# A change to a kernel

A Trainium2 kernel in raw Bass. Each change is traced through the code before it is run; then its result is given, and at the end why.

## The inputs

From the reference program:

~~~python
kernel_name = 'mk_gps_d1_gnn_r8_762b44'
~~~

The reference program's inputs, by name, type and shape:

~~~text
x: float32 [6250, 256]
src: int32 [100000]
dst: int32 [100000]
L0_gnn_fc1_w: float32 [256, 256]
L0_gnn_attn_l1: float32 [8, 32]
L0_gnn_attn_r1: float32 [8, 32]
L0_gnn_bias1: float32 [256]
L0_gnn_fc2_w: float32 [256, 256]
L0_gnn_attn_l2: float32 [1, 256]
L0_gnn_attn_r2: float32 [1, 256]
L0_gnn_bias2: float32 [256]
L0_gnn_wb0: float32 [256, 256]
L0_gnn_bb0: float32 [256]
L0_gnn_wb1: float32 [256, 512]
L0_gnn_bb1: float32 [256]
L0_mix_w_qkv: float32 [256, 768]
L0_mix_b_qkv: float32 [768]
L0_mix_norm_g: float32 [256]
L0_mix_norm_b: float32 [256]
L0_mix_w_fc1: float32 [256, 768]
L0_mix_b_fc1: float32 [768]
L0_mix_w_fc2: float32 [768, 256]
L0_mix_b_fc2: float32 [256]
L0_ffn_gate_w: float32 [256, 8]
L0_ffn_gate_b: float32 [8]
L0_ffn_w1: float32 [8, 256, 1024]
L0_ffn_b1: float32 [8, 1024]
L0_ffn_w2: float32 [8, 1024, 256]
L0_ffn_b2: float32 [8, 256]
~~~

## The kernel

This version passes the check below. Parts that the changes do not touch are left out, as marked.

~~~python
from contextlib import ExitStack
import concourse.bass as bass
from concourse import mybir
# ... lines 4 to 9 stand in the diff
P = 128
N, D = 6250, 256
NODES_T = 125
NT = N // NODES_T
E = 100000
ET = -(-E // P)
ROWS = 112
RT = 7
ET_PAD = ROWS * RT
# ... lines 19 to 25 stand in the diff
H1, D1 = 8, 32
BIG = 1e30
PAD_DST = 1000000
EPS = 1e-5
HIDDEN = 3 * D
# ... lines 31 to 34 left out
assert NODES_T * NT == N and ET + NT - 1 <= BATCHES * GROUP and ET < ET_PAD and CAP <= SLOTS and BATCHES % UNROLL == 0
class Memory:
    pass
class Chain:
    def __init__(self, eng, sem, turn=0, per_turn=0, base=0):
        self.eng, self.sem, self.turn, self.per_turn, self.base, self.n = eng, sem, turn, per_turn, base, 0
    def done(self, ins):
        ins.then_inc(self.sem, 1)
        self.n += 1
        return self.n
    def wait(self, n=None):
        n = self.n if n is None else n
        self.eng.wait_ge(self.sem, self.turn * self.per_turn + (self.base + n))
# ... lines 48 to 57 left out
def build_steps(nc, m):
    with ExitStack() as scope:
        ei = sb(nc, scope, "ei", [ROWS, RT, ROW_E], I32)
# ... lines 61 to 70 left out
        edge_i = sb(nc, scope, "edge_i", [P, RT], I32)
        node_t = sb(nc, scope, "node_t", [P, RT])
        node_i = sb(nc, scope, "node_i", [P, RT], I32)
# ... lines 74 to 91 left out
        stored = m.sem("step_tables_stored")
        turned = m.sem("steps_turned")
        copied = m.sem("steps_copied")
        own = m.sem("steps_dve")
# ... lines 96 to 98 left out
        with nc.Block() as block:
            @block.gpsimd
            def _(pool):
# ... lines 102 to 106 left out
                pool.affine_select(out=m.ident[:, :], in_=m.ident[:, :], compare_op=ALU.not_equal, fill=1.0,
# ... lines 108 to 126 left out
            def _(sp):
# ... lines 128 to 140 left out
                rest = E - (E // P) * P
                row = E // P - (RT - 1) * ROWS
                sp.dma_start(ei[0:1, 0, P + 1:ROW_E], m.dst[0:WIN - 1].rearrange("(a b) -> a b", a=1)).then_inc(loaded, 16)
                sp.dma_start(ei[row:row + 1, RT - 1, 0:rest], m.src[E - rest:E].rearrange("(a b) -> a b", a=1)
                             ).then_inc(loaded, 16)
                sp.dma_start(ei[row:row + 1, RT - 1, P:P + 1 + rest],
                             m.dst[E - rest - 1:E].rearrange("(a b) -> a b", a=1)).then_inc(loaded, 16)
                n_loads += 3
                sp.wait_ge(own, 1)
# ... lines 150 to 153 left out
                sp.dma_start(fin_b[:, :], m.last_step.rearrange("(a b) -> a b", a=1).to_broadcast([P, ET_PAD])
                             ).then_inc(fin_moved, 16)
                sp.wait_ge(tiles_known, 1)
                sp.dma_start(m.step_node.rearrange("(c p) -> p c", p=P), node_i[:, :]).then_inc(stored, 16)
                sp.wait_ge(flags_made, 1)
                whole = STEPS // P
                part = STEPS - whole * P
                for k, t in ((None, dl), (0, flag), (1, flag)):
                    there = m.step_dl if k is None else m.step_flags[k]
                    here = t if k is None else t[:, k]
                    sp.dma_start(there[0:whole * P].rearrange("(c p) e -> p c e", p=P),
                                 here[:, 0:whole, :]).then_inc(stored, 16)
                    sp.dma_start(there[whole * P:STEPS], here[0:part, whole, :]).then_inc(stored, 16)
                sp.dma_start(m.step_cont.rearrange("(c p) -> p c", p=P), cont[:, :]).then_inc(stored, 16)
# ... lines 168 to 174 stand in the diff
                me = Chain(dve, own)
                dve.wait_ge(loaded, 16 * n_loads)
                me.done(dve.tensor_copy(ef[:, :, :], ei[:, :, :]))
                me.wait()
                dve.wait_ge(consts, 8)
                me.done(dve.tensor_scalar(last[:, :], ef[:, :, ROW_E - 2], float(N - 1), None, ALU.min))
                me.wait()
                for t in range(RT):
                    me.done(dve.tensor_scalar(junk[0:ROWS, 0:NT - 1], bounds[0:ROWS, :], last[:, t:t + 1], None,
                                              ALU.is_le, ALU.add, accum_out=crossed[:, t:t + 1]))
                    me.wait()
                dve.tensor_tensor(fin[:, :], crossed[:, :], tile_no[:, :], ALU.add).then_inc(fin_ready, 1)
                dve.wait_ge(fin_moved, 32)
                for c in range(RT):
                    me.done(dve.tensor_scalar(junk[:, :], fin_b[:, :], step_no[:, c:c + 1], None,
                                              ALU.is_lt, ALU.add, accum_out=edge_t[:, c:c + 1]))
                    me.wait()
                me.done(dve.tensor_tensor(node_t[:, :], step_no[:, :], edge_t[:, :], ALU.subtract))
# ... lines 193 to 196 left out
                me.done(dve.tensor_scalar(base[:, :], node_t[:, :], float(NODES_T), None, ALU.mult))
# ... lines 198 to 201 left out
                for c in range(RT):
                    me.done(dve.tensor_scalar(dl[:, c, :], rows[:, c, P + 1:ROW_E - 1], base[:, c:c + 1], None,
                                              ALU.subtract))
# ... lines 205 to 209 left out
                me.done(dve.scalar_tensor_tensor(valid[:, :, :], dl[:, :, :], float(NODES_T - 1), ge[:, :, :],
                                                 ALU.is_le, ALU.mult))
                me.wait()
                for k in range(2):
                    me.done(dve.scalar_tensor_tensor(flag[:, k], edge[:, k], -BIG, valid[:, :, :],
                                                     ALU.mult, ALU.mult))
                me.done(dve.tensor_scalar(flag[:, 2], valid[:, :, :], 2 * BIG, -BIG, ALU.mult, ALU.add))
                me.done(dve.tensor_scalar(ge[:, :, 0], edge[:, 0, :, 0], -1.0, 1.0, ALU.mult, ALU.add))
                me.wait()
                me.done(dve.tensor_tensor(ge[:, :, 0], ge[:, :, 0], valid[:, :, 0], ALU.mult))
                me.wait()
                me.done(dve.scalar_tensor_tensor(cont[:, :], dl[:, :, 0], 1.0, ge[:, :, 0], ALU.add, ALU.mult))
                me.wait()
                dve.tensor_scalar(cont[:, :], cont[:, :], -1.0, None, ALU.add).then_inc(flags_made, 1)
                for q in range(3 * RT):
                    c = q // 3
                    w = min(P, STEPS - c * P)
# ... lines 227 to 230 left out
            def _(pe):
# ... lines 232 to 234 left out
                for q in range(3 * RT):
                    c = q // 3
                    w = min(P, STEPS - c * P)
# ... lines 238 to 241 left out
def fold_weights(nc, m):
    with ExitStack() as scope:
# ... lines 244 to 247 left out
        head_of = sb(nc, scope, "head_of", [P, 2, H1])
        mask = sb(nc, scope, "mask", [P, 2, H1])
        spread = sb(nc, scope, "spread", [P, 2, 2 * H1 + 2])
# ... lines 251 to 256 left out
        own = m.sem("weights_dve")
        folded = m.sem("weights_folded")
# ... lines 259 to 270 left out
        with nc.Block() as block:
            @block.sync
            def _(sp):
                nonlocal loads
                def load(to, frm):
                    nonlocal loads
                    sp.dma_start(to, frm).then_inc(loaded, 16)
                    loads += 1
                for k, name in enumerate(["L0_gnn_fc1_w", "L0_gnn_wb0", "L0_gnn_fc2_w"]):
                    load(raw[:, :, k * D:k * D + D], m.io[name].rearrange("(r p) c -> p r c", p=P))
                load(raw[:, :, 3 * D:5 * D], m.io["L0_gnn_wb1"].rearrange("(r p) c -> p r c", p=P))
                load(wqkv[:, :, :], m.io["L0_mix_w_qkv"].rearrange("(r p) c -> p r c", p=P))
                for k, name in enumerate(["L0_gnn_attn_l1", "L0_gnn_attn_r1", "L0_gnn_attn_l2", "L0_gnn_attn_r2"]):
                    load(att[:, :, k], m.io[name].rearrange("h d -> (h d)").rearrange("(r p) -> p r", p=P))
# ... lines 285 to 300 left out
            def _(pe):
# ... lines 302 to 306 left out
                pe.wait_ge(folded, 1)
# ... lines 308 to 312 left out
                ins.then_inc(folded, 1)
            @block.vector
            def _(dve):
# ... lines 316 to 329 left out
                dve.sem_inc(folded, 1)
# ... lines 331 to 333 left out
                dve.wait_ge(folded, 2)
# ... lines 335 to 339 left out
def project_nodes(nc, m):
    with ExitStack() as scope:
# ... lines 342 to 349 left out
        pT = [ps(nc, scope, f"pT{k}") for k in range(2)]
# ... lines 351 to 364 left out
        own = m.sem("proj_dve")
        base_ready = m.sem("proj_base")
        with nc.Block() as block:
# ... lines 368 to 388 left out
            def _(pool):
                pool.memset(xn[:, :, D:D + 1], 1.0).then_inc(base_ready, 1)
                for u in range(2):
                    pool.memset(stage[:, u, 0:H1 * (D1 + 1)], 1.0).then_inc(base_ready, 1)
# ... lines 393 to 396 left out
            def _(dve):
# ... lines 398 to 402 left out
                with nc.vector.Fori(0, NT // 2) as i:
                    me = Chain(dve, own, i, 8)
                    for u in range(2):
# ... lines 406 to 411 left out
                        dve.tensor_scalar(mv[:, 0, 1:2], mv[:, 1, 1:2], EPS, None, ALU.add).then_inc(var_ready, 1)
# ... lines 413 to 450 left out
            def _(act):
                with nc.scalar.Fori(0, NT // 2) as i:
                    for u in range(2):
                        t = i * 2 + u
                        act.wait_ge(xT_done, t + 1)
                        act.copy(xT[:, u].rearrange("p c n -> p (c n)"), pT[u][:, 0:2 * NODES_T]).then_inc(xT_ready, 1)
                        act.wait_ge(proj_done, t + 1)
                        act.copy(stage[:, u, 0:H1 * (D1 + 1)].rearrange("p (h c) -> p h c", h=H1)[:, :, 0:D1],
                                 pA[u][0:NODES_T, 0:D].rearrange("p (h c) -> p h c", h=H1)).then_inc(m.act_own, 1)
                        act.copy(stage[:, u, H1 * (D1 + 1):], pA[u][0:NODES_T, D:D + H1]).then_inc(m.act_own, 1)
                        act.copy(m.er1[:, bass.ds(t, 1), :], pA[u][0:NODES_T, D + H1:D + 2 * H1].rearrange("p (a h) -> p a h", a=1)).then_inc(m.act_own, 1)
                        act.copy(skip[:, u].rearrange("p k d -> p (k d)"), pZ[u][0:NODES_T, :]).then_inc(m.act_own, 1)
# ... lines 463 to 470 left out
def mixer_attention(nc, m):
    with ExitStack() as scope:
# ... lines 473 to 485 left out
        own = m.sem("mix_dve")
# ... lines 487 to 492 left out
        with nc.Block() as block:
# ... lines 494 to 503 left out
            def _(pe):
# ... lines 505 to 507 left out
                pe.wait_ge(own, 1)
# ... lines 509 to 514 left out
                pe.wait_ge(own, 2)
                pe.matmul(pb[3][0:1, 0:D], nrow[:, :], bv, start=False, stop=True).then_inc(pe_done, 1)
                pe.wait_ge(own, 5)
# ... lines 518 to 590 left out
def mixer(nc, m):
    W = 2 * NODES_T
    with ExitStack() as scope:
# ... lines 594 to 621 left out
        own = m.sem("mixer_dve")
# ... lines 623 to 629 left out
        with nc.Block() as block:
            @block.sync
            def _(sp):
                def turn(p, u, i):
                    at = bass.ds(p * W, W)
                    sp.wait_ge(used, p + 1)
                    sp.dma_start(xn[:, u], m.xn_d[at, :].rearrange("(k p) d -> p k d", p=NODES_T)).then_inc(inn[u], 16)
                    sp.dma_start(xT[:, u], m.xT_d[bass.ds(p * 2 * P, 2 * P), :].rearrange("(k p) d -> p k d", p=P)
                                 ).then_inc(inn[u], 16)
                both(nc.sync, turn)
            @block.gpsimd
            def _(pool):
                def turn(p, u, i):
                    pool.wait_ge(var_ready, p + 1)
                    pool.tensor_tensor(rstd[:, :], var[:, :], m.half[0:NODES_T, :].to_broadcast([NODES_T, 2]), ALU.pow).then_inc(rstd_ready, 1)
                both(nc.gpsimd, turn)
            @block.vector
            def _(dve):
# ... lines 648 to 650 left out
                def turn(p, u, i):
                    me = Chain(dve, own, p, 10)
                    dve.wait_ge(xf_done, p + 1)
                    me.done(dve.tensor_tensor(r[:, u].rearrange("p k d -> p (k d)"), xn[:, u].rearrange("p k d -> p (k d)"),
                                              pX[0:NODES_T, :], ALU.add))
# ... lines 656 to 663 left out
                    me.done(dve.tensor_scalar(var[:, :], mv[:, :, 1], EPS, None, ALU.add))
# ... lines 665 to 667 left out
                    for k in range(2):
                        me.done(dve.tensor_scalar(hn[:, k, :], r[:, u, k, :], mv[:, k, 0:1], rstd[:, k:k + 1],
                                                  ALU.subtract, ALU.mult))
# ... lines 671 to 674 left out
                    me.done(dve.tensor_tensor(o[:, u].rearrange("p k d -> p (k d)"), r[:, u].rearrange("p k d -> p (k d)"),
                                              pY[0:NODES_T, :], ALU.add))
# ... lines 677 to 680 left out
                both(nc.vector, turn)
            @block.tensor
            def _(pe):
                def turn(p, u, i):
                    pe.wait_ge(inn[u], 32 * i + 32)
                    for k in range(2):
                        at = pX[0:NODES_T, k * D:k * D + D]
                        for c in range(2):
                            pe.matmul(at, xT[:, u, k, c * NODES_T:(c + 1) * NODES_T], m.wx[:, c, :], start=(c == 0), stop=False)
                        ins = pe.matmul(at, m.ones[0:1, 0:NODES_T], m.brow[:, 3, :], start=False, stop=True)
                    ins.then_inc(xf_done, 1)
                    pe.wait_ge(hn_ready, p + 1)
                    for c in range(2):
                        for k in range(2):
                            ins = pe.transpose(pH[:, c * W + k * NODES_T:c * W + (k + 1) * NODES_T],
                                               hn[:, k, c * P:c * P + P], m.ident[0:NODES_T, 0:NODES_T])
                    ins.then_inc(hT_done, 1)
                    pe.wait_ge(hT_ready, p + 1)
                    for q in range(6):
                        if q >= 4:
                            pe.wait_ge(gelu_done, p * 6 + (q - 3))
                        for c in range(2):
                            ins = pe.matmul(pF[q % 4][:, 0:W], m.wf1[:, c, q * P:q * P + P], hT[:, c, :],
                                            start=(c == 0), stop=(c == 1))
                        ins.then_inc(fc1_done, 1)
                    pe.wait_ge(gelu_done, p * 6 + 6)
                    for k in range(2):
                        at = pY[0:NODES_T, k * D:k * D + D]
                        for q in range(6):
                            pe.matmul(at, gT[:, q, k * NODES_T:(k + 1) * NODES_T], m.wf2[:, q, :], start=(q == 0), stop=False)
                        ins = pe.matmul(at, m.ones[0:1, 0:NODES_T], m.brow[:, 2, :], start=False, stop=True)
                    ins.then_inc(fc2_done, 1)
                both(nc.tensor, turn)
            @block.scalar
            def _(act):
                def turn(p, u, i):
                    act.wait_ge(hT_done, p + 1)
                    act.copy(hT[:, :, :].rearrange("p c n -> p (c n)"), pH[:, 0:2 * W]).then_inc(hT_ready, 1)
                    for q in range(6):
                        act.wait_ge(fc1_done, p * 6 + (q + 1))
                        act.activation(gT[:, q, :], pF[q % 4][:, 0:W], ACT.Gelu, bias=m.b1col[:, q:q + 1]
                                       ).then_inc(gelu_done, 1)
                    act.wait_ge(out_ready, p + 1)
                    act.dma_start(m.mix_d[bass.ds(p * W, W), :].rearrange("(k p) d -> p k d", p=NODES_T), o[:, u]
                                  ).then_inc(sent[u], 16)
                both(nc.scalar, turn)
                act.wait_ge(sent[0], 16 * (pairs - pairs // 2) + 16)
                act.wait_ge(sent[1], 16 * (pairs // 2) + 16)
def convolve(nc, m, name, heads, width, table, er, acc, degree):
    H, C = heads, width + 1
    W = H * C + (1 if degree else 0)
    ROW = H * C + H
    folded = H == 1
    with ExitStack() as scope:
        def t(n, shape, dt=F32):
            return sb(nc, scope, f"{name}_{n}", shape, dt)
        idx = t("idx", [P, UNROLL, GROUP], I32)
# ... lines 738 to 746 stand in the diff
        bw = t("bw", [H, GE])
        carry = t("carry", [H, 1])
        fall = t("fall", [H, 1])
        ln_scale = t("ln_scale", [H, NODES_T])
        scale = t("scale", [NODES_T, H])
        ex = t("ex", [P, GROUP, H])
        wr = t("wr", [P, GROUP, W]) if not folded else None
        pE = ps(nc, scope, f"{name}_pE")
        pT = ps(nc, scope, f"{name}_pT", (P, GE))
# ... lines 756 to 758 left out
        loaded = [s(f"flags_in{u}") for u in range(2)]
        gathered = [s(f"rows_in{u}") for u in range(UNROLL)]
        idx_ready, rows_used, scans_done = s("idx_ready"), s("rows_used"), s("scans_done")
        hotT_ready, er_ready, er_done = s("hotT_ready"), s("er_ready"), s("er_done")
# ... lines 763 to 781 stand in the diff
                    for k in range(2):
# ... lines 783 to 790 stand in the diff
                    pool.wait_ge(rows_used, n + 1)
                    pool.sem_inc(m.hold, 1)
                    pool.tensor_copy(idx[:, u, :], m.idx_all[:, bass.ds(n * GROUP, GROUP)]).then_inc(idx_ready, 1)
                    pool.wait_ge(idx_ready, n + 1)
# ... lines 795 to 798 left out
                            in_offset=bass.IndirectOffsetOnAxis(ap=idx[:, u, k:k + 1].bitcast(U32), axis=0),
                        ).then_inc(gathered[u], 16)
                gather(0, 0)
                turns(nc.gpsimd, lambda b, u, i: gather(b + 1, (u + 1) % UNROLL))
# ... lines 803 to 828 stand in the diff
                def one_hot_edges(me, n, par):
                    if not folded:
                        me.done(dve.tensor_tensor(hot[:, par],
                                                  m.dl_all[:, bass.ds(n * GROUP, GROUP)].rearrange("p (k a) -> p k a", a=1)
                                                  .to_broadcast([P, GROUP, NODES_T]),
                                                  m.iota[:, :].rearrange("p (a n) -> p a n", a=1)
                                                  .to_broadcast([P, GROUP, NODES_T]), ALU.is_equal))
                def edge_logits(me, n, q, fill):
                    dve.wait_ge(er_done, n + 1)
# ... lines 838 to 868 stand in the diff
                            ins = dve.tensor_scalar(hot[:, 0, k, :], m.iota[:, :], m.dl_all[:, bass.ds(b * GROUP + k, 1)],
                                                    ex[:, k, :], ALU.is_equal, ALU.mult)
                            ins.then_inc(wr_ready, 1)
                    else:
                        dve.tensor_tensor(wr[:, :, 0:H * C].rearrange("p k (h c) -> p k h c", h=H),
                                          rows[:, u, :, 0:H * C].rearrange("p k (h c) -> p k h c", h=H),
# ... lines 875 to 928 stand in the diff
                turns(nc.vector, turn)
            @block.tensor
            def _(pe):
                def spread_er(n, par):
# ... lines 933 to 940 stand in the diff
                    for k in range(GROUP):
# ... lines 942 to 948 stand in the diff
                    ins.then_inc(c_back, 1)
                    pe.wait_ge(sel_ready, n + 1)
                    pe.matmul(pE[0:NODES_T, 256:256 + H], ln_scale[:, :], m.ident[0:H, 0:H], start=True, stop=True
                              ).then_inc(sel_done, 1)
                def sum_step(b, u, k):
                    if folded:
                        pe.wait_ge(wr_ready, b * GROUP + (k + 1))
                    elif k == 0:
                        pe.wait_ge(wr_ready, b + 1)
                    pe.wait_ge(add_done, b * GROUP + (k + 1))
                    pe.matmul(pA[k % 4][0:NODES_T, 0:W], hot[:, 0 if folded else u % 2, k, :],
                              rows[:, u, k, 0:C] if folded else wr[:, k, :], start=True, stop=True).then_inc(agg_done, 1)
                spread_er(0, 0)
                turn_logits(0)
                turn_max(0)
# ... lines 964 to 973 stand in the diff
def finish_first(nc, m):
    with ExitStack() as scope:
        z0 = sb(nc, scope, "z0", [NODES_T, 2, D])
        z1 = sb(nc, scope, "z1", [NODES_T, 2, D])
        inv = sb(nc, scope, "inv", [NODES_T, NT, H1])
# ... lines 979 to 982 left out
        pT = [ps(nc, scope, f"qT{k}") for k in range(2)]
# ... lines 984 to 989 left out
        own, ones_in = m.sem("finish_first_dve"), m.sem("second_ones")
        with nc.Block() as block:
# ... lines 992 to 1013 left out
            def _(dve):
                start = Chain(dve, own)
# ... lines 1016 to 1018 left out
                acc = m.acc[:, :, :]
                start.done(dve.tensor_scalar(inv[:, :, :], acc[:, :, 0:H1 * C1].rearrange("p t (h c) -> p t h c", h=H1)[:, :, :, D1],
                                             1e-30, None, ALU.max))
                start.done(dve.tensor_scalar(m.norm[:, :], acc[:, :, H1 * C1], 1.0, None, ALU.max))
# ... lines 1023 to 1026 left out
                with nc.vector.Fori(0, NT // 2) as i:
                    me = Chain(dve, own, i, 10, start.n)
                    for u in range(2):
                        t = i * 2 + u
                        dve.wait_ge(inn[u], 32 * i + 32)
                        me.done(dve.tensor_tensor(
                            h[:, u, :].rearrange("p (h c) -> p h c", h=H1),
                            m.acc[:, bass.ds(t, 1), 0:H1 * C1].rearrange("p a (h c) -> p (a h) c", h=H1)[:, :, 0:D1],
                            inv[:, bass.ds(t, 1), :].rearrange("p a h -> p h a").to_broadcast([NODES_T, H1, D1]), ALU.mult))
                        me.done(dve.scalar_tensor_tensor(z0[:, u, :], z0[:, u, :], m.norm[:, bass.ds(t, 1)],
                                                         m.bias_b[0:NODES_T, 0, :], ALU.mult, ALU.add))
                        me.wait()
                        me.done(dve.tensor_tensor(h[:, u, :], h[:, u, :], z0[:, u, :], ALU.add))
# ... lines 1040 to 1045 left out
                        me.done(dve.tensor_tensor(z1n[:, u, :], z1[:, u, :], pZ[u][0:NODES_T, 0:D], ALU.add))
# ... lines 1047 to 1051 left out
            def _(pe):
                with nc.tensor.Fori(0, NT // 2) as i:
                    for u in range(2):
                        t = i * 2 + u
                        pe.wait_ge(h_ready, t + 1)
                        for c in range(2):
                            ins = pe.transpose(pT[u][:, c * NODES_T:(c + 1) * NODES_T], h[:, u, c * P:c * P + P],
# ... lines 1059 to 1067 left out
            def _(act):
                act.wait_ge(ones_in, 1)
                with nc.scalar.Fori(0, NT // 2) as i:
                    for u in range(2):
                        t = i * 2 + u
                        act.wait_ge(hT_done, t + 1)
                        act.copy(hT[:, :, :].rearrange("p c n -> p (c n)"), pT[u][:, 0:2 * NODES_T]).then_inc(hT_ready, 1)
                        act.wait_ge(proj_done, t + 1)
                        act.wait_ge(sent[u], 32 * i + 32)
                        act.copy(stage[:, u, 0:D], pA[u][0:NODES_T, 0:D]).then_inc(m.act_own2, 1)
                        act.copy(stage[:, u, C2:C2 + 1], pA[u][0:NODES_T, D:D + 1]).then_inc(m.act_own2, 1)
                        act.copy(m.er2[:, bass.ds(t, 1), :], pA[u][0:NODES_T, D + 1:D + 2].rearrange("p (a h) -> p a h", a=1)).then_inc(m.act_own2, 1)
                        act.wait_ge(m.act_own2, t * 3 + 3)
                        act.sem_inc(m.second_copied2, 1)
def route(nc, m):
    with ExitStack() as scope:
# ... lines 1084 to 1098 left out
        before = sb(nc, scope, "before", [NODES_T, NT, EXPERTS])
# ... lines 1100 to 1107 left out
        pT = ps(nc, scope, "rT")
# ... lines 1109 to 1113 left out
        xT_done, xT_ready, gate_done, own = s("route_xT_done"), s("route_xT_ready"), s("gate_done"), s("route_dve")
# ... lines 1115 to 1118 left out
        with nc.Block() as block:
# ... lines 1120 to 1213 left out
            def _(act):
                with nc.scalar.Fori(0, NT) as t:
                    act.wait_ge(xT_done, t + 1)
                    act.copy(xT[:, :, :].rearrange("p c n -> p (c n)"), pT[:, 0:2 * NODES_T]).then_inc(xT_ready, 1)
        wide = [NODES_T, NT, EXPERTS]
        rep = lambda a: a.rearrange("p (t a) -> p t a", a=1).to_broadcast(wide)
        with nc.Block() as block:
# ... lines 1221 to 1282 left out
            def _(act):
                act.wait_ge(hot_ready, 1)
                act.activation(logit[:, :, :], logit[:, :, :], ACT.Exp).then_inc(exp_done, 1)
# ... lines 1286 to 1309 left out
def experts(nc, m):
# ... lines 1311 to 1313 left out
    with ExitStack() as scope:
# ... lines 1315 to 1322 left out
        pT = [ps(nc, scope, f"eT{k}") for k in range(2)]
# ... lines 1324 to 1333 left out
        def turns(eng, body):
            with eng.Fori(0, EXPERTS // 2) as i:
                for v in range(2):
                    for u in range(2):
                        body(i * 4 + (v * 2 + u), v, u, i, i * 2 + v)
        with nc.Block() as block:
            @block.sync
            def _(sp):
                def turn(n, v, u, i, e):
                    if u == 0:
                        sp.wait_ge(w_used, e + 1)
                        sp.dma_start(w1[:, v], m.w1_flat[bass.ds(e * D, D), :].rearrange("(r p) f -> p r f", p=P)).then_inc(w_in[v], 16)
                        sp.dma_start(w2[:, v], m.w2_flat[bass.ds(e * FF, FF), :].rearrange("(q p) d -> p q d", p=P)).then_inc(w_in[v], 16)
                        sp.dma_start(b1[:, v], m.io["L0_ffn_b1"][bass.ds(e, 1), :].rearrange("a (q p) -> p (a q)", p=P)).then_inc(w_in[v], 16)
                        sp.dma_start(b2[:, v, :], m.io["L0_ffn_b2"][bass.ds(e, 1), :]).then_inc(w_in[v], 16)
                    sp.wait_ge(x_used, n + 1)
                    sp.dma_start(xr[:, u], m.xbuf[bass.ds(n * W, W), :].rearrange("(k p) d -> p k d", p=NODES_T)).then_inc(x_in[u], 16)
                turns(nc.sync, turn)
            @block.tensor
            def _(pe):
                def turn(n, v, u, i, e):
                    pe.wait_ge(x_in[u], 32 * i + (16 * v + 16))
                    for c in range(2):
                        for k in range(HT):
                            ins = pe.transpose(pT[c][:, k * NODES_T:(k + 1) * NODES_T], xr[:, u, k, c * P:c * P + P],
                                               m.ident[0:NODES_T, 0:NODES_T])
                    ins.then_inc(xT_done, 1)
                    pe.wait_ge(w_in[v], 64 * i + 64)
                    pe.wait_ge(xT_ready, n + 1)
                    for q in range(FQ):
                        if q >= 4:
                            pe.wait_ge(h_ready if q % 2 == 0 else h_act, n * (FQ // 2) + (q - 4) // 2 + 1)
                        for c in range(2):
                            ins = pe.matmul(pF[q % 4][:, 0:W], w1[:, v, c, q * P:q * P + P], xT[:, c, :],
                                            start=(c == 0), stop=(c == 1))
                        ins.then_inc(fc1_done, 1)
                    pe.wait_ge(h_ready, n * (FQ // 2) + FQ // 2)
                    pe.wait_ge(h_act, n * (FQ // 2) + FQ // 2)
                    for k in range(HT):
                        pe.wait_ge(y_ready, n * HT + (k + 1))
                        at = pY[k % 2][0:NODES_T, 0:D]
                        for q in range(FQ):
                            pe.matmul(at, hT[:, q, k * NODES_T:(k + 1) * NODES_T], w2[:, v, q, :], start=(q == 0), stop=False)
                        ins = pe.matmul(at, m.ones[0:1, 0:NODES_T], b2[:, v, :], start=False, stop=True)
                        ins.then_inc(fc2_done, 1)
                turns(nc.tensor, turn)
            @block.scalar
            def _(act):
                def turn(n, v, u, i, e):
                    act.wait_ge(xT_done, n + 1)
                    act.copy(xT[:, 0, :], pT[0][:, 0:W]).then_inc(m.xTe_own, 1)
                    act.copy(xT[:, 1, :], pT[1][:, 0:W]).then_inc(m.xTe_own, 1)
                    act.wait_ge(m.xTe_own, n * 2 + 2)
                    act.sem_inc(xT_ready, 1)
                    for q in range(1, FQ, 2):
                        act.wait_ge(fc1_done, n * FQ + (q + 1))
                        act.activation(hT[:, q, :], pF[q % 4][:, 0:W], ACT.Relu, bias=b1[:, v, q:q + 1]).then_inc(h_act, 1)
                    act.wait_ge(y_ready, n * HT + (HT + 2))
                    act.dma_start(m.ybuf[bass.ds(n * W, W), :].rearrange("(k p) d -> p k d", p=NODES_T), y[:, u]).then_inc(sent[u], 16)
# ... lines 1393 to 1396 left out
            def _(dve):
                for given, k in ((w_used, 2), (x_used, 2), (y_ready, 2), (sent[0], 16), (sent[1], 16)):
                    dve.sem_inc(given, k)
                def turn(n, v, u, i, e):
                    for q in range(0, FQ, 2):
                        dve.wait_ge(fc1_done, n * FQ + (q + 1))
                        dve.tensor_scalar(hT[:, q, :], pF[q % 4][:, 0:W], b1[:, v, q:q + 1], 0.0, ALU.add, ALU.max).then_inc(h_ready, 1)
                    dve.sem_inc(x_used, 1)
                    dve.wait_ge(sent[u], 32 * i + (16 * v + 16))
                    for k in range(HT):
                        dve.wait_ge(fc2_done, n * HT + (k + 1))
                        dve.tensor_copy(y[:, u, k, :], pY[k % 2][0:NODES_T, 0:D]).then_inc(y_ready, 1)
                    if u == 1:
                        dve.sem_inc(w_used, 1)
                turns(nc.vector, turn)
def combine(nc, m, out):
    K = 10
    with ExitStack() as scope:
        at = sb(nc, scope, "read10", [NODES_T, K], I32)
# ... lines 1416 to 1421 left out
        moved, y_in, x_in, done, own, sent = s("read_moved"), s("y_in"), s("x2_in"), s("combined"), s("combine_dve"), s("out_sent")
        lims = s("limits")
        with nc.Block() as block:
# ... lines 1425 to 1450 left out
            def _(dve):
# ... lines 1452 to 1454 left out
                with nc.vector.Fori(0, NT // K) as i:
                    me = Chain(dve, own, i, 9 + K)
                    dve.wait_ge(y_in, 16 * K * i + 16 * K)
                    for k in range(K):
                        me.done(dve.tensor_scalar(yr[:, k, :], yr[:, k, :], m.prob[:, bass.ds(i * K + k, 1)], None, ALU.mult))
# ... lines 1460 to 1471 left out
                    me.done(dve.tensor_tensor(x2[:, :, :], x2[:, :, :], r[:, :, :], ALU.add))
# ... lines 1473 to 1478 left out
ROW1, ROW2 = H1 * C1 + H1, C2 + 1
def gps_layer(nc, io, out):
    with ExitStack() as ctx:
# ... lines 1482 to 1500 left out
        m.step_dl = dram("step_dl", [STEPS, P])
        m.step_flags = dram("step_flags", [2, STEPS, P])
        m.step_node = dram("step_node", [RT * P], I32)
# ... lines 1504 to 1509 left out
        m.xbuf = dram("xbuf", [XROWS, D])
        m.ybuf = dram("ybuf", [EXPERTS * SLOTS, D])
        t = lambda name, shape, dt=F32: sb(nc, ctx, name, shape, dt)
        m.ident, m.ones, m.lane, m.iota = t("ident", [P, P]), t("ones", [P, P]), t("lane", [P, 1]), t("iota", [P, NODES_T])
# ... lines 1514 to 1520 stand in the diff
        m.er1, m.er2 = t("er1", [NODES_T, NT, H1]), t("er2", [NODES_T, NT, 1])
        m.brow, m.bias_b = t("brow", [1, 6, D]), t("bias_b", [P, 2, D])
        m.gate_w, m.gate_bb = t("gate_w", [P, 2, EXPERTS]), t("gate_bb", [P, EXPERTS])
        m.prob, m.read_at, m.slot10 = t("prob", [NODES_T, NT]), t("read_at", [NODES_T, NT], I32), t("slot10", [NODES_T, 10], I32)
# ... lines 1525 to 1545 left out
        with ExitStack() as conv:
            m.acc = sb(nc, conv, "acc", [NODES_T, NT, H1 * C1 + 1])
            phase(convolve, "conv1", H1, D1, m.tab1, m.er1, m.acc, True)
            phase(finish_first)
            phase(convolve, "conv2", 1, D, m.tab2, m.er2, m.acc, False)
# ... lines 1551 to 1573 left out
~~~

## The check

Each version is built for the chip and then run in the instruction-level simulator with its race detector on. The run must end, and the outputs must be finite and agree with the reference within bounds. A version can fail by a data race, a semaphore race, a deadlock, NaN or inf, wrong values, a read of memory that it has not written, or a refusal by the build. The simulator fills memory that was never written with NaN and refuses most reads of bytes that still belong to an earlier tile.

## Change 1, to the kernel above

~~~diff
--- before.py
+++ after.py
@@ -4,6 +4,7 @@
 F32 = mybir.dt.float32
 I32 = mybir.dt.int32
 U32 = mybir.dt.uint32
+BF16 = mybir.dt.bfloat16
 ALU = mybir.AluOpType
 ACT = mybir.ActivationFunctionType
 AX = mybir.AxisListType.X
@@ -19,7 +20,7 @@
 GROUP = 8
 BATCHES = 104
 UNROLL = 4
-STEPS = (BATCHES + 1) * GROUP
+STEPS = (BATCHES + 2) * GROUP
 GE = GROUP * P
 WIN = P + 2
 ROW_E = P + WIN
@@ -168,7 +169,7 @@
                 sp.wait_ge(stored, 16 * 8)
                 sp.dma_start(m.node_tab[:, :], m.step_node[0:STEPS].rearrange("(a b) -> a b", a=1)).then_inc(stored, 16)
                 sp.dma_start(m.cont_dl[:, :], bass.AP(tensor=m.step_cont.tensor, offset=0,
-                                                      ap=[[0, H1], [GROUP, BATCHES + 1]])).then_inc(stored, 16)
+                                                      ap=[[0, H1], [GROUP, BATCHES + 2]])).then_inc(stored, 16)
                 sp.wait_ge(stored, 16 * 10)
             @block.vector
             def _(dve):
@@ -738,9 +739,11 @@
         rows = t("rows", [P, UNROLL, GROUP, ROW])
         dl_b = t("dl_b", [NODES_T, 2, GE])
         flags = t("flags", [H, 2, 2, GE])
-        hotT = t("hotT", [NODES_T, GE])
+        hotT = t("hotT", [NODES_T, GE], BF16)
         hot = t("hot", [P, 2, GROUP, NODES_T])
-        er_s = t("er_s", [NODES_T, 2, GROUP, H])
+        parts = t("parts", [NODES_T, NT, 3, H], BF16)
+        rest = t("rest", [NODES_T, 2, NT, H])
+        er_s = t("er_s", [NODES_T, 2, GROUP, 3, H], BF16)
         z = t("z", [P, GROUP, H])
         lz = t("lz", [P, GROUP, H])
         fw = t("fw", [H, GE])
@@ -763,19 +766,18 @@
         lz_ready, lzT_done, c_back = s("lz_ready"), s("lzT_done"), s("c_back")
         sel_ready, sel_done, scale_ready = s("sel_ready"), s("sel_done"), s("scale_ready")
         t_ready, ex_ready, wr_ready = s("t_ready"), s("ex_ready"), s("wr_ready")
-        agg_done, add_done, own, er_used = s("agg_done"), s("add_done"), s("own"), s("er_used")
+        agg_done, add_done, own, parts_ready = s("agg_done"), s("add_done"), s("own"), s("parts_ready")
         def turns(eng, body):
             with eng.Fori(0, BATCHES // UNROLL) as i:
                 for u in range(UNROLL):
                     body(i * UNROLL + u, u, i)
-        def after(u, i, ring):
-            n = u + 1
+        def after(u, i, ring, ahead=1):
+            n = u + ahead
             return n % ring, i * (UNROLL // ring) + n // ring
         with nc.Block() as block:
             @block.sync
             def _(sp):
                 def load(n, u):
-                    sp.wait_ge(scans_done, n + 1)
                     sp.dma_start(dl_b[:, u, :],
                                  m.step_dl[bass.ds(n * GROUP, GROUP), :].rearrange("(a s) e -> a (s e)", a=1)
                                  .to_broadcast([NODES_T, GE])).then_inc(loaded[u], 16)
@@ -783,8 +785,12 @@
                         sp.dma_start(flags[:, u, k, :],
                                      m.step_flags[k, bass.ds(n * GROUP, GROUP), :].rearrange("(a s) e -> a (s e)", a=1)
                                      .to_broadcast([H, GE])).then_inc(loaded[u], 16)
+                def turn(b, u, i):
+                    sp.wait_ge(scans_done, b + 1)
+                    load(b + 2, u % 2)
                 load(0, 0)
-                turns(nc.sync, lambda b, u, i: load(b + 1, (u + 1) % 2))
+                load(1, 1)
+                turns(nc.sync, turn)
             @block.gpsimd
             def _(pool):
                 def gather(n, u):
@@ -803,26 +809,31 @@
             @block.scalar
             def _(act):
                 regs = [act.alloc_register(f"{name}_act{k}") for k in range(UNROLL * GROUP)]
-                def begin(n, par, lot):
-                    act.wait_ge(er_used, n + 1)
+                def take_er(par, lot):
                     for k in range(GROUP):
                         j = act.snap(lot[k], min_val=0, max_val=NT - 1)
-                        act.copy(er_s[:, par, k:k + 1, :], er[:, bass.ds(j, 1), :]).then_inc(er_ready, 1)
+                        act.copy(er_s[:, par, k:k + 1].rearrange("p a c h -> p a (c h)"),
+                                 parts[:, bass.ds(j, 1)].rearrange("p a c h -> p a (c h)")).then_inc(er_ready, 1)
+                def exps(n):
+                    act.wait_ge(sel_done, n + 1)
+                    act.activation(scale[:, :], pE[0:NODES_T, 256:256 + H], ACT.Exp).then_inc(scale_ready, 1)
                     act.wait_ge(t_ready, n + 1)
                     act.activation(ex[:, :, :], z[:, :, :], ACT.Exp).then_inc(ex_ready, 1)
-                    act.wait_ge(sel_done, n + 1)
-                    act.activation(scale[:, :], pE[0:NODES_T, 256:256 + H], ACT.Exp).then_inc(scale_ready, 1)
                 def turn(b, u, i):
                     if u == 0:
-                        act.load(regs, m.node_tab[0:1, bass.ds(i * (UNROLL * GROUP) + GROUP, UNROLL * GROUP)])
-                    begin(b + 1, (u + 1) % 2, regs[u * GROUP:(u + 1) * GROUP])
-                act.load(regs[0:GROUP], m.node_tab[0:1, 0:GROUP])
-                begin(0, 0, regs[0:GROUP])
+                        act.load(regs, m.node_tab[0:1, bass.ds(i * (UNROLL * GROUP) + 2 * GROUP, UNROLL * GROUP)])
+                    exps(b + 1)
+                    take_er(u % 2, regs[u * GROUP:(u + 1) * GROUP])
+                act.wait_ge(parts_ready, 1)
+                act.load(regs[0:2 * GROUP], m.node_tab[0:1, 0:2 * GROUP])
+                take_er(0, regs[0:GROUP])
+                exps(0)
+                take_er(1, regs[GROUP:2 * GROUP])
                 turns(nc.scalar, turn)
             @block.vector
             def _(dve):
                 regs = [dve.alloc_register(f"{name}_dve{k}") for k in range(UNROLL * GROUP)]
-                def one_hot_nodes(me, n, par, fill):
+                def one_hot_nodes(n, par, fill):
                     dve.wait_ge(loaded[par], fill * 48 + 48)
                     dve.tensor_scalar(hotT[:, :], dl_b[:, par, :], m.lane[0:NODES_T, :], None, ALU.is_equal
                                       ).then_inc(hotT_ready, 1)
@@ -838,31 +849,41 @@
                     dve.wait_ge(gathered[q], fill * (16 * GROUP) + 16 * GROUP)
                     me.done(dve.tensor_tensor(z[:, :, :], rows[:, q, :, H * C:ROW],
                                               pE[:, 0:GROUP * H].rearrange("p (k h) -> p k h", k=GROUP), ALU.add))
+                    yield
                     me.wait()
-                    dve.sem_inc(er_used, 1)
                     me.done(dve.scalar_tensor_tensor(lz[:, :, :], z[:, :, :], 0.2, z[:, :, :], ALU.mult, ALU.max))
+                    yield
                     me.wait()
                     dve.tensor_tensor(lz[:, :, :], lz[:, :, :],
                                       m.in_all[:, bass.ds(n * GROUP, GROUP)].rearrange("p (k a) -> p k a", a=1)
                                       .to_broadcast([P, GROUP, H]), ALU.min).then_inc(lz_ready, 1)
-                def running_max(me, n, par):
+                def forward_max(me, n, par):
                     dve.wait_ge(lzT_done, n + 1)
-                    me.done(dve.tensor_tensor_scan(fw[:, :], flags[:, par, 0, :], pT[0:H, :], carry[:, 0:1], ALU.add, ALU.max))
-                    me.wait()
+                    me.forward = me.done(dve.tensor_tensor_scan(fw[:, :], flags[:, par, 0, :], pT[0:H, :], carry[:, 0:1],
+                                                                ALU.add, ALU.max))
+                def backward_max(me, n, par):
+                    me.wait(me.forward)
                     dve.tensor_tensor_scan(bw[:, ::-1], flags[:, par, 1, ::-1], fw[:, ::-1], -BIG, ALU.add, ALU.max
                                            ).then_inc(scans_done, 1)
-                    dve.wait_ge(scans_done, n + 3)
-                    me.done(dve.tensor_tensor(fall[:, :], carry[:, :], bw[:, 0:1], ALU.subtract))
-                    me.wait()
-                    me.done(dve.tensor_copy(carry[:, :], fw[:, GE - 1:GE]))
+                def carry_over(me, n):
+                    dve.wait_ge(scans_done, n + 1)
+                    me.fell = me.done(dve.tensor_tensor(fall[:, :], carry[:, :], bw[:, 0:1], ALU.subtract))
+                def carry_scale(me, n):
+                    me.wait(me.fell)
                     dve.tensor_scalar(ln_scale[:, :], m.iota[0:H, :], m.cont_dl[0:H, bass.ds(n, 1)], fall[:, 0:1],
                                       ALU.is_equal, ALU.mult).then_inc(sel_ready, 1)
-                def shifted(me, n):
+                    me.done(dve.tensor_copy(carry[:, :], fw[:, GE - 1:GE]))
+                def running_max(me, n, par):
+                    forward_max(me, n, par)
+                    backward_max(me, n, par)
+                    carry_over(me, n)
+                    carry_scale(me, n)
+                def shifted(n):
                     dve.wait_ge(c_back, n + 1)
                     dve.tensor_tensor(z[:, :, :], lz[:, :, :],
                                       pB[:, 0:GROUP * H].rearrange("p (k h) -> p k h", k=GROUP), ALU.subtract
                                       ).then_inc(t_ready, 1)
-                def weighted(me, b, u):
+                def weighted(b, u):
                     dve.wait_ge(ex_ready, b + 1)
                     if folded:
                         for k in range(GROUP):
@@ -875,54 +896,74 @@
                                           ex[:, :, :].rearrange("p k (h a) -> p k h a", a=1)
                                           .to_broadcast([P, GROUP, H, C]), ALU.mult).then_inc(wr_ready, 1)
                 start = Chain(dve, own)
-                for given, n in ((scans_done, 2), (rows_used, UNROLL), (er_used, 2), (add_done, 4)):
+                for given, n in ((rows_used, UNROLL), (add_done, 4)):
                     dve.sem_inc(given, n)
                 start.done(dve.memset(acc[:, :, :], 0.0))
                 start.done(dve.memset(carry[:, :], -BIG))
                 if degree:
                     start.done(dve.memset(wr[:, :, W - 1:W], 1.0))
-                start.wait()
-                one_hot_nodes(start, 0, 0, 0)
+                left = er[:, :, :]
+                for k in range(3):
+                    start.done(dve.tensor_copy(parts[:, :, k, :], left))
+                    start.wait()
+                    if k < 2:
+                        start.done(dve.tensor_tensor(rest[:, k], left, parts[:, :, k, :], ALU.subtract))
+                        start.wait()
+                        left = rest[:, k]
+                dve.sem_inc(parts_ready, 1)
+                one_hot_nodes(0, 0, 0)
                 one_hot_edges(start, 0, 0)
-                edge_logits(start, 0, 0, 0)
+                for _ in edge_logits(start, 0, 0, 0):
+                    pass
                 running_max(start, 0, 0)
-                shifted(start, 0)
+                one_hot_nodes(1, 1, 0)
+                shifted(0)
                 start.wait()
                 def turn(b, u, i):
                     me = Chain(dve, own, b, 6 if folded else 7, start.n)
                     if u == 0:
                         dve.load(regs, m.node_tab[0:1, bass.ds(i * (UNROLL * GROUP), UNROLL * GROUP)])
                     nodes = [dve.snap(r, min_val=0, max_val=NT - 1) for r in regs[u * GROUP:(u + 1) * GROUP]]
-                    par, fill = after(u, i, 2)
+                    par, _fill = after(u, i, 2)
                     q, qfill = after(u, i, UNROLL)
-                    one_hot_nodes(me, b + 1, par, fill)
-                    weighted(me, b, u)
-                    one_hot_edges(me, b + 1, par)
-                    edge_logits(me, b + 1, q, qfill)
-                    if not folded:
-                        dve.wait_ge(wr_ready, b + 1)
-                        dve.sem_inc(rows_used, 1)
-                    def scale_over():
-                        part = acc[:, bass.ds(nodes[0], 1), 0:H * C].rearrange("p a (h c) -> p (a h) c", h=H)
-                        dve.wait_ge(scale_ready, b + 1)
-                        me.done(dve.tensor_tensor(part, part, scale[:, :].rearrange("p (h a) -> p h a", a=1)
-                                                  .to_broadcast([NODES_T, H, C]), ALU.mult))
                     def add(k):
                         part = acc[:, bass.ds(nodes[k], 1), 0:W]
                         if k == 0:
-                            me.wait()
+                            me.wait(scaled)
                         else:
                             dve.wait_ge(add_done, b * GROUP + (k + 4))
                         dve.wait_ge(agg_done, b * GROUP + (k + 1))
                         dve.tensor_tensor(part, part, pA[k % 4][0:NODES_T, 0:W].rearrange("p (a c) -> p a c", a=1),
                                           ALU.add).then_inc(add_done, 1)
-                    scale_over()
-                    for k in range(4):
-                        add(k)
-                    running_max(me, b + 1, par)
-                    for k in range(4, GROUP):
-                        add(k)
-                    shifted(me, b + 1)
+                    weighted(b, u)
+                    one_hot_edges(me, b + 1, par)
+                    logits = edge_logits(me, b + 1, q, qfill)
+                    next(logits)
+                    part = acc[:, bass.ds(nodes[0], 1), 0:H * C].rearrange("p a (h c) -> p (a h) c", h=H)
+                    dve.wait_ge(add_done, b * GROUP + 4)
+                    dve.wait_ge(scale_ready, b + 1)
+                    scaled = me.done(dve.tensor_tensor(part, part, scale[:, :].rearrange("p (h a) -> p h a", a=1)
+                                                       .to_broadcast([NODES_T, H, C]), ALU.mult))
+                    next(logits)
+                    add(0)
+                    for _ in logits:
+                        pass
+                    if not folded:
+                        dve.wait_ge(wr_ready, b + 1)
+                        dve.sem_inc(rows_used, 1)
+                    add(1)
+                    add(2)
+                    forward_max(me, b + 1, par)
+                    add(3)
+                    backward_max(me, b + 1, par)
+                    add(4)
+                    carry_over(me, b + 1)
+                    add(5)
+                    carry_scale(me, b + 1)
+                    add(6)
+                    one_hot_nodes(b + 2, *after(u, i, 2, 2))
+                    shifted(b + 1)
+                    add(7)
                     if folded:
                         dve.sem_inc(rows_used, 1)
                     me.close()
@@ -933,8 +974,9 @@
                     pe.wait_ge(hotT_ready, n + 1)
                     pe.wait_ge(er_ready, n * GROUP + GROUP)
                     for k in range(GROUP):
-                        ins = pe.matmul(pE[:, k * H:(k + 1) * H], hotT[:, k * P:(k + 1) * P], er_s[:, par, k, :],
-                                        start=True, stop=True)
+                        for c in range(3):
+                            ins = pe.matmul(pE[:, k * H:(k + 1) * H], hotT[:, k * P:(k + 1) * P], er_s[:, par, k, c, :],
+                                            start=(c == 0), stop=(c == 2))
                     ins.then_inc(er_done, 1)
                 def turn_logits(n):
                     pe.wait_ge(lz_ready, n + 1)
@@ -942,7 +984,7 @@
                         ins = pe.transpose(pT[0:H, k * P:(k + 1) * P], lz[:, k, :], m.ident[:, :])
                     ins.then_inc(lzT_done, 1)
                 def turn_max(n):
-                    pe.wait_ge(scans_done, n + 3)
+                    pe.wait_ge(scans_done, n + 1)
                     pe.sem_inc(m.hold, 1)
                     for k in range(GROUP):
                         ins = pe.transpose(pB[:, k * H:(k + 1) * H], bw[:, k * P:(k + 1) * P], m.ident[0:H, 0:H])
@@ -964,10 +1006,9 @@
                 def turn(b, u, i):
                     pe.wait_ge(scale_ready, b + 1)
                     spread_er(b + 1, (u + 1) % 2)
-                    for k in range(2):
-                        sum_step(b, u, k)
+                    sum_step(b, u, 0)
                     turn_logits(b + 1)
-                    for k in range(2, GROUP):
+                    for k in range(1, GROUP):
                         sum_step(b, u, k)
                     turn_max(b + 1)
                 turns(nc.tensor, turn)
@@ -1514,7 +1555,7 @@
         m.zeros, m.half, m.zrow = t("zeros", [P, D + 1]), t("half", [P, 1]), t("zrow", [NODES_T, D])
         m.idx_all, m.dl_all = t("idx_all", [P, STEPS], I32), t("dl_all", [P, STEPS])
         m.in_all = t("in_all", [P, STEPS])
-        m.node_tab, m.cont_dl = t("node_tab", [1, STEPS], I32), t("cont_dl", [H1, BATCHES + 1])
+        m.node_tab, m.cont_dl = t("node_tab", [1, STEPS], I32), t("cont_dl", [H1, BATCHES + 2])
         m.norm = t("norm", [NODES_T, NT])
         m.w1e, m.wb0T, m.wb1T = t("w1e", [P, 2, D + 16]), t("wb0T", [P, 2, D]), t("wb1T", [P, 4, D])
         m.w2e, m.wqT, m.wkv = t("w2e", [P, 2, D + 2]), t("wqT", [P, 2, D]), t("wkv", [P, 2, 2 * D])
~~~

### Trace

1. The diff in order.
- `BF16` is added. `STEPS` goes from 840 to 848, and the `cont_dl` DMA and tile go from 105 to 106 columns.
- `hotT` and `er_s` become bf16. `er_s` gains a dimension of 3. `parts` (bf16) and `rest` (fp32) are new.
- `er_used` is replaced by `parts_ready`.
- SP loads two batches ahead. `scans_done` loses its initial 2.
- ACT copies from `parts` two batches ahead, and does the scale before `ex`.
- DVE builds `parts`, splits the scans, interleaves the adds, and makes `hotT` for b+2 in turn b.
- PE does three accumulating matmuls per group, waits `scans_done` n+1, and runs `turn_logits` after one sum instead of two.

2. Tables. STEPS // P = 6 and part = 80, and column 6 of a [P, 7, ...] tile has 128 rows. `stored` still counts 1 + 6 + 1 = 8. RT * P = 896 steps are computed, so rows 840 to 847 lie within the written range. `cont_dl` reads offsets up to 105 * 8 = 840. The ACT register load ends at 25 * 32 + 16 + 32 = 848, exactly STEPS. The node clamp is in lines left out; steps 834 to 839 already ran past NT there.

3. Does SP overwrite a buffer still in use? `load(b + 2, u % 2)` waits `scans_done` b+1. Scan n alone brings the count to n+1, so scan b is over. Its forward half was waited for by `me.wait(me.forward)`. `dl_b` of b was read by `one_hot_nodes(b)`, whose `hotT_ready` led to `er_done`, awaited before scan b. The last load is n = 105, into slot 1 with fill 52: 53 loads, 2544. `after(3, 25, 2, 2)` gives n = 5, slot 1, fill 50 + 2 = 52, so the wait is 52 * 48 + 48 = 2544. Loads sharing `loaded[par]` are never in flight together, since load b was awaited in full before scan b.

4. `hotT` has one buffer. In turn b, `one_hot_nodes(b + 2)` overwrites what `spread_er(b + 1)` reads. Earlier in the same turn `edge_logits(me, b + 1, ...)` waits `er_done` b+2, carried by the last matmul of that spread. In the start, `one_hot_nodes(1, 1, 0)` follows `er_done` 1. PE asks `hotT_ready` b+2, met by the tile for b+1; the tile for b+2 cannot be written until that spread ends. Closed.

5. `er_used` is gone: what protects `er_s`? In turn b ACT writes slot b % 2, last read by `spread_er(b)`. Before that `exps(b + 1)` waits `sel_done` b+2, given by PE in `turn_max(b + 1)`, after that spread; matmuls complete in program order, as the Trainium skill's TensorE page states. `er_ready` at spread n is n * 8 + 8, the total through take n, all from ACT in order. `parts` is written by DVE, each copy followed by `start.wait()`, then `parts_ready` is raised; ACT waits for 1.

6. Operands and numbers. `hotT` is 0/1, exact in bf16. Three bf16 terms of successive remainders carry about 24 bits. Both matmul operands are bf16, the output fp32. For H = 1 a group is 6 bytes, so starts are 2-byte aligned, enough for bf16 in SBUF. The three matmuls of k are consecutive with start only at c == 0. That start clears bits in the whole bank, but earlier groups are closed and their data stays, per the Trainium skill's PSUM page.

7. `pE` bank: the matmul at column 256 is read by ACT, and `spread_er(b + 1)` waits `scale_ready` b+1. DVE's read of batch b ended before `lz_ready`, which PE awaited. Scale now precedes `ex`, so does `scale_ready` stop covering `pB`, read by `shifted(b)`? `turn_max(b + 1)` needs `scans_done` b+2, which DVE issues after `weighted(b)` awaited `ex_ready` b+1, behind `t_ready` b+1. Closed.

8. Is `scale` overwritten early? `exps(b + 1)` needs `sel_ready` b+2 from `carry_scale`, and `add(0)` before it did `me.wait(scaled)`. `ln_scale` and `fall` of b were consumed before `scale_ready` b+1, awaited before `scaled`. `bw` of b was read before `c_back`, which `shifted(b)` awaited. `carry` is copied after `me.wait(me.fell)`; the next turn's `me.wait()` after z covers that copy before `forward_max`. `z`, `lz` and `ex` are protected by `ex_ready`, `lzT_done` and the PE sums leading to `c_back`.

9. Accumulator. Before `scaled`, DVE waits `add_done` 8b + 4: initial 4 plus all 8b earlier adds. `add(k)` waits 8b + k + 4, all adds before it; `add(0)` waits `scaled`. Chain count for conv1: edges, z, scaled, lz, forward, fall, carry copy = 7; conv2 has 6. Both match.

10. Deadlock, turn b. PE spreads b+1 with `hotT` and `er_s` from the previous turn, then sum 0. DVE does z, scaled, lz, add 0, then `lz_ready`; PE transposes, then sums 1 onward. Sum 4 needs add 0, and sum 7 needs add 3, which stands before the backward scan. `turn_max(b + 1)` follows sum 7 and needs that scan and `sel_ready`, both ahead of `shifted`. Add 7 sits behind `shifted`, but no PE step of this turn needs it. ACT then gives scale and ex. At b = 0 the same holds with initial 4; at b = 103 the extra `hotT` and `er_s` for 105 have no reader. No cycle.

11. Add 7 is now the last DVE write. Is it ended before the next phase reads `acc`? `me.close` and the phase boundary are unseen. The earlier version's last activations, into `ex` and `scale`, were likewise awaited by no printed line, so the boundary has to order unfinished writes.

12. Space: `parts` +2400, `rest` +3200, `er_s` +256, `hotT` -2048, tables about +132: near 3.9 KB in conv1. The total cannot be formed with scopes left out. The semaphore count is unchanged.

13. Weighing: no ordering gap, count mismatch or cycle was found. The riskiest new access is the early write of the single `hotT`, closed by `dve.wait_ge(er_done, n + 1)`; next is `er_s` without `er_used`, closed by `sel_done`. The unseen SBUF total remains a small doubt. The forecast is a pass.

Verdict before the run: it passes the check (chance of passing: 83 in 100).

### Result

The version passed the check.

## Why change 1 passed

A near version failed with a data race:

~~~text
RaceCondition: Single-core race (core 0)
READ(acc) without proper synchronization with prior op WRITE(acc) which is DVE instruction #665, but this READ is only synchronized with DVE instructions through #664.
Prior Instruction I-2400 : DVE TensorTensor out=[dt.float32@acc_set:R[DVE_tmp_2405][[13250, 125], [1, 265]]] in=[dt.float32@acc_set:R[DVE_tmp_2405][[13250, 125], [1, 265]], dt.float32@ps_conv1_pA3_set:[[512, 125], [1, 265]]] op=AluOpType.add  update:S[conv1_add_done]++1
[cut]
~~~

From that version to this one:

~~~diff
--- before.py
+++ after.py
@@ -941,4 +941,5 @@
                     next(logits)
                     part = acc[:, bass.ds(nodes[0], 1), 0:H * C].rearrange("p a (h c) -> p (a h) c", h=H)
+                    dve.wait_ge(add_done, b * GROUP + 4)
                     dve.wait_ge(scale_ready, b + 1)
                     scaled = me.done(dve.tensor_tensor(part, part, scale[:, :].rearrange("p (h a) -> p h a", a=1)
~~~

The weakest place is the first access to `acc` in a turn. Before, `shifted` came after `add(7)`. Its `t_ready` let ACT run `exp`, whose `ex_ready` DVE awaited in `weighted`. That chain ended behind `add(7)`, so the next turn's scaling was ordered after it.

Now `add(7)` follows `shifted(b + 1)`, so the same chain stops one instruction short. No `me.wait` helps either: the first `me.wait()` of a turn now comes after the scaling, where the earlier code ran the whole of `edge_logits`, with its waits on DVE instructions later than `add(7)`, before the scaling.

The line that closes this is `dve.wait_ge(add_done, b * GROUP + 4)`. The initial 4 plus 8 adds per finished turn is exactly that value, so all earlier adds have ended.

The near version lacks only this line. Its message has a read of `acc` synchronized through DVE #664, while the write is #665, an add from `pA3` that updates `conv1_add_done`. `pA[3]` serves only `add(3)` and `add(7)`, and `add(3)` stands before `shifted`, so #665 is `add(7)`; #664 fits the preceding `shifted`. The reader is the scaling, because each add is ordered after the earlier adds by `add_done` or `me.wait(scaled)`, and the one added wait, placed before the scaling, removes the report. The message prints the reader's buffer but cuts its instruction.

The deciding rule comes from the message: a DVE read needs a wait or an explicit drain that covers the earlier DVE write. The Trainium skill's VectorE page agrees that same-engine order alone does not make a read after write safe. This version has not been run on a chip.

The trace in hindsight. The forecast was right. Step 9 decided it: it quotes the count 8b + 4 before `scaled`, which recounts as the initial 4 plus 8b adds, and that is the line the near version lacks. The last step ranked the early `hotT` write as riskiest, while the near run broke at the scaling of `acc`. Step 11 rested on the unseen phase boundary, step 12 on an unformed space total, and step 2 left the node clamp to lines left out. The pass settles all three for the build and simulator.

To carry over. When an accumulating write is moved behind the instruction whose completion signal used to cover it, check that the next turn's first read of that buffer is still ordered after the write, for example by a wait on the write's own semaphore, even on the same engine.
